# A change to a kernel

A Trainium2 kernel in raw Bass. Each change is traced through the code before it is run; then its result is given, and at the end why.

## The inputs

From the reference program:

~~~python
kernel_name = 'mk_gnn_resnorm_d2_gnn_r32_7a3b46'
~~~

The reference program's inputs, by name, type and shape:

~~~text
x: float32 [50000, 256]
src: int32 [25000]
dst: int32 [25000]
edge_attr_256: float32 [25000, 256]
L0_gnn_W_conv: float32 [4, 256, 256]
L0_gnn_b_conv: float32 [4, 256]
L0_gnn_W_edge: float32 [4, 256, 256]
L0_gnn_b_edge: float32 [4, 256]
L0_gnn_gamma: float32 [4, 256]
L0_gnn_beta: float32 [4, 256]
L1_gnn_W: float32 [256, 256]
L1_gnn_M: float32 [256, 256]
~~~

## The kernel

This version passes the check below. Parts that the changes do not touch are left out, as marked.

~~~python
from contextlib import ExitStack
import concourse.bass as bass
from concourse import mybir
ALU = mybir.AluOpType
ACT = mybir.ActivationFunctionType
F32 = mybir.dt.float32
I32 = mybir.dt.int32
U8 = mybir.dt.uint8
P = 128
D = 256
H = D // P
QUAD = 4
SLOTS = 4
N = 50000
E = 25000
LAYERS = 4
EPS = 1e-5
CHUNKS = -(-E // P)
EP = CHUNKS * P
EGROUPS = CHUNKS // QUAD
CH = CHUNKS // 2
NGROUPS = -(-N // (P * QUAD))
# ... lines 23 to 31 left out
def over_groups(eng, first, last, step):
    g = first
    while g < last and (g < SLOTS or g % SLOTS):
        step(*place(g))
        g += 1
    rounds = (last - g) // SLOTS
    if rounds > 0:
        with eng.Fori(g // SLOTS, g // SLOTS + rounds) as k:
            for q in range(SLOTS):
                step(k, q)
        g += SLOTS * rounds
    while g < last:
        step(*place(g))
        g += 1
def place(g):
    return g // SLOTS, g % SLOTS
def ahead(k, q, by=1):
    turn, q = (q + by) // SLOTS, (q + by) % SLOTS
    return (k + turn if turn > 0 else k - -turn if turn < 0 else k), q
def behind(k, q, by=1):
    return ahead(k, q, -by)
def number(k, q):
    return SLOTS * k + q, q % 2, SLOTS // 2 * k + q // 2
def starts(k, q, groups):
    return isinstance(k, int) and SLOTS * k + q < groups
def wait(eng, sem, value):
    if not isinstance(value, int) or value > 0:
        eng.wait_ge(sem, value)
def wait_alone(eng, sem, value, passed):
    wait(eng, sem, value)
    if not isinstance(value, int):
        eng.sem_inc(passed, 1)
def gnn_kernel(nc, x, src, dst, edge, w_conv, b_conv, w_edge, b_edge, gamma, beta, l1_w, l1_m, out):
    ctx = ExitStack()
    with ctx:
        def sb(name, shape, dt=F32):
            return ctx.enter_context(nc.sbuf_tensor(name, shape, dt))
        def sem(name):
            return ctx.enter_context(nc.semaphore(name))
        def slots(name, n=2):
            return [sem(f"{name}{i}") for i in range(n)]
        nodes = nc.dram_tensor("nodes", [NP, D], F32).ap()
        sums = nc.dram_tensor("sums", [SUMS, D], F32).ap()
        edge_t = nc.dram_tensor("edge_t", [EGROUPS, P, H * QUAD * P], F32).ap()
# ... lines 76 to 81 left out
        edge_v = edge.rearrange("(c p) f -> p c f", p=P)
# ... lines 83 to 90 left out
        be = sb("be", [P, LAYERS, H])
# ... lines 92 to 94 left out
        ident = sb("ident", [P, P])
# ... lines 96 to 115 left out
        stats = sb("stats", [P, H, NGROUPS, 6])
        mv = sb("mv", [P, H, 2])
        rstd = sb("rstd", [P, H])
        scale = sb("scale", [P, H])
        shift = sb("shift", [P, H])
        tmp = sb("tmp", [P, H])
        diag = sb("diag", [P, H, P])
        scale_row = sb("scale_row", [P, D])
# ... lines 124 to 130 stand in the diff
        mid = sb("mid", [P, 2, QUAD, D])
        res = sb("res", [P, 2, QUAD, D])
        drow = sb("drow", [P, 2, QUAD * P], I32)
        same = sb("same", [P, 2, QUAD, P])
        same_all = sb("same_all", [P, CHUNKS, P], U8)
        ln_stats = sb("ln_stats", [P, 2, QUAD, 6])
        ln_mv = sb("ln_mv", [P, 2, QUAD, 2])
        ln_std = sb("ln_std", [P, 2, QUAD])
# ... lines 139 to 151 stand in the diff
        raw_loaded = sem("raw_loaded")
        const_made = sem("const_made")
        prep = sem("prep")
        prep_pe = sem("prep_pe")
        links_made = sem("links_made")
        tables_stored = sem("tables_stored")
        stage_copied = sem("stage_copied")
        row_idx_loaded = sem("row_idx_loaded")
# ... lines 160 to 166 stand in the diff
        got_scaled = sem("got_scaled")
        msg_summed = sem("msg_summed")
        msg_made = sem("msg_made")
        e_turned = sem("e_turned")
        e_turned_out = sem("e_turned_out")
        e_product = sem("e_product")
        e_updated = sem("e_updated")
        sums_made = sem("sums_made")
        sums_out = sem("sums_out")
        sums_stored, e_stored = map(slots, ("sums_stored", "e_stored"))
# ... lines 177 to 182 left out
        rows_loaded, dn_got = slots("rows_loaded", SLOTS), slots("dn_got", SLOTS)
        nodes_stored, x_loaded = slots("nodes_stored"), slots("x_loaded")
# ... lines 185 to 190 left out
        back = sem("back")
        rows_out = sem("rows_out")
        ln = sem("ln")
        bn = sem("bn")
        bn_row = sem("bn_row")
# ... lines 196 to 201 stand in the diff
        steps = sem("row_steps")
        NS = (EGROUPS + 1) // 2, EGROUPS // 2
        ND = NGROUPS // 2
        NS4 = [len(range(q, EGROUPS, SLOTS)) for q in range(SLOTS)]
        ND4 = [len(range(q, NGROUPS, SLOTS)) for q in range(SLOTS)]
        SPARSE = LAYERS + 2
        LAST = LAYERS
        FINAL = LAYERS + 1
        BN_STEPS = 6
        LN_STEPS = 4
        def ln_read(d, k, q, ago=0):
            return LN_STEPS * (NGROUPS * (d - LAST) + SLOTS * k + q - ago) + 2
        block = ctx.enter_context(nc.Block())
        @block.sync
        def _(sp):
# ... lines 217 to 223 left out
            for to, of in ((bc, b_conv), (be, b_edge), (gam, gamma), (bet, beta)):
                sp.dma_start(to[:, :, :], of).then_inc(loaded, 16)
            sp.wait_ge(const_made, 4)
            sp.dma_start(row_of_v, zero_rows[:, :]).then_inc(tables_stored, 16)
            sp.dma_start(sums[ZERO:ZERO + P, :], res[:, 0, 0, :]).then_inc(tables_stored, 16)
            sp.wait_ge(tables_stored, 32)
            def sparse_load(s, k, q):
                g, p, i = number(k, q)
                u, v = NS[p] * s + i, NS4[q] * s + k
                if s == 0:
# ... lines 234 to 250 stand in the diff
                sp.dma_start(sums_v[:, bass.ds(g * QUAD, QUAD), :], res[:, p, :, :]).then_inc(sums_stored[p], 16)
                if s < LAYERS:
                    wait_alone(sp, e_updated, H * (EGROUPS * s + g + 1), sp_passed)
                    sp.dma_start(edge_t[bass.ds(g, 1), :, :].rearrange("o p f -> (o p) f"),
                                 tout[:, p, :, :].rearrange("p h j -> p (h j)")).then_inc(e_stored[p], 16)
            def dense_load(d, k, q):
                g, p, i = number(k, q)
                wait_alone(sp, turned, NGROUPS * d + g - SLOTS + 1, sp_passed)
                if d == FINAL:
                    wait_alone(sp, ln, ln_read(d, k, q, SLOTS), sp_passed)
                table = x_v if d == 0 else nodes_v
                sp.dma_start(rows[:, q, :, :], table[:, bass.ds(g * QUAD, QUAD), :]).then_inc(rows_loaded[q], 16)
            def input_load(k, q):
                g, p, i = number(k, q)
                wait_alone(sp, ln, ln_read(LAST, k, q, 2), sp_passed)
                sp.dma_start(ein[:, p, :].rearrange("p (t f) -> p t f", f=D),
                             x_v[:, bass.ds(g * QUAD, QUAD), :]).then_inc(x_loaded[p], 16)
            def dense_store(d, k, q):
                g, p, i = number(k, q)
                if d < LAST:
                    wait_alone(sp, rows_out, NGROUPS * d + g + 1, sp_passed)
                else:
                    wait_alone(sp, ln_out, NGROUPS * (d - LAST) + g + 1, sp_passed)
                table = out_v if d == FINAL else nodes_v
                sp.dma_start(table[:, bass.ds(g * QUAD, QUAD), :], res[:, p, :, :]).then_inc(nodes_stored[p], 16)
            for s in range(SPARSE):
                if s > 0:
# ... lines 278 to 291 stand in the diff
                sp.dma_start(run_last[:, :, :], edges[:, :, P - 1, :]).then_inc(runs_loaded, 16)
                sp.dma_start(run_first[:, :, :], edges[:, :, 0, :]).then_inc(runs_loaded, 16)
                if s > 0:
                    for p in range(2):
                        sp.wait_ge(nodes_stored[p], 16 * ND * s)
                else:
                    for p in range(2):
                        sp.wait_ge(rows_scattered[p], 16 * QUAD * NS[p])
                    sp.dma_start(row_idx[:, :], row_of_v).then_inc(row_idx_loaded, 16)
                for g in range(SLOTS - 1):
                    dense_load(s, *place(g))
# ... lines 303 to 318 left out
                for p in range(2):
                    sp.wait_ge(nodes_stored[p], 16 * ND * (s + 1))
        @block.gpsimd
        def _(pool):
            nc.gpsimd.memset(ones[:, :], 1.0).then_inc(const_made, 1)
            nc.gpsimd.memset(res[:, 0, :, :], 0.0).then_inc(const_made, 1)
# ... lines 325 to 334 left out
            pool.wait_ge(prep, 10)
# ... lines 336 to 342 left out
            for s in range(SPARSE):
# ... lines 344 to 355 left out
                def sparse_step(k, q):
# ... lines 357 to 359 left out
                def sparse_gather(k, q):
# ... lines 361 to 363 left out
                    nc.gpsimd.tensor_copy(idx[:, q, :], src_i[:, bass.ds(g * QUAD, QUAD)]).then_inc(idx_staged, 1)
                    wait_alone(pool, idx_staged, (EGROUPS + NGROUPS) * s + g + 1, pool_passed)
                    if s < FINAL:
                        wait_alone(pool, msg_made, EGROUPS * s + g - SLOTS + 1, pool_passed)
                    else:
                        wait_alone(pool, seg_turned, g - SLOTS + 1, pool_passed)
                    for c in range(QUAD):
                        gather(x if s == 0 else nodes, idx[:, q, c:c + 1], got[:, q, c, :], sp_got[q])
                if s > 0:
                    for p in range(2):
                        pool.wait_ge(nodes_stored[p], 16 * ND * s)
                else:
                    pool.wait_ge(prep, 10)
# ... lines 377 to 381 left out
                for q in range(SLOTS):
                    pool.wait_ge(sp_got[q], 16 * QUAD * NS4[q] * (s + 1))
                def dense_gather(k, q):
# ... lines 385 to 387 left out
                    nc.gpsimd.tensor_copy(idx[:, q, :], row_idx[:, bass.ds(g * QUAD, QUAD)]).then_inc(idx_staged, 1)
                    wait_alone(pool, idx_staged, (EGROUPS + NGROUPS) * s + EGROUPS + g + 1, pool_passed)
                    if s < FINAL:
                        wait_alone(pool, turned, NGROUPS * s + g - SLOTS + 1, pool_passed)
                    else:
                        wait_alone(pool, ln, ln_read(s, k, q, SLOTS), pool_passed)
# ... lines 394 to 396 left out
                for p in range(2):
                    pool.wait_ge(sums_stored[p], 16 * NS[p] * (s + 1))
                pool.wait_ge(runs_stored, 16 * (s + 1))
                over_groups(pool, 0, NGROUPS, dense_gather)
                for q in range(SLOTS):
                    pool.wait_ge(dn_got[q], 16 * QUAD * ND4[q] * (s + 1))
        @block.tensor
        def _(pe):
            pe.wait_ge(prep, 1)
            pe.wait_ge(const_made, 8)
            for i, ps in enumerate((ps_in, ps_agg, ps_out)):
                for h in range(2):
                    last = nc.tensor.transpose(ps[:, 0, h * CH:(h + 1) * CH], rawf[:, i, h, :], ident[0:CH, 0:CH])
            last.then_inc(prep_pe, 1)
            pe.wait_ge(prep, 2)
            nc.tensor.matmul(ps_back[:, 0, 0:CHUNKS], sel_last[:, :], dcol[:, :], start=True, stop=True)
# ... lines 413 to 436 stand in the diff
                    g, p, i = number(k, q)
# ... lines 438 to 444 stand in the diff
                            last = nc.tensor.matmul(ps_out[:, ho, :], we[:, s, h, ho * P:(ho + 1) * P], src_t[:, h, :],
                                                    start=(h == 0), stop=(h == H - 1))
                        last.then_inc(e_product, 1)
                def sum_messages(k, q):
                    g, p, i = number(k, q)
                    pe.wait_ge(same_made, EGROUPS * s + g + 1)
                    pe.wait_ge(msg_made, EGROUPS * s + g + 1)
                    wait(pe, sums_out, EGROUPS * s + g)
                    for c in range(QUAD):
                        last = nc.tensor.matmul(as_rows(ps_agg)[:, c, :], same[:, p, c, :], mid[:, p, c, :],
# ... lines 455 to 469 stand in the diff
                    g, p, i = number(k, q)
                    u, v = NS[p] * s + i, NS4[q] * s + k
                    pe.wait_ge(sp_got[q], 16 * QUAD * (v + 1))
                    pe.wait_ge(same_made, EGROUPS * s + g + 1)
                    wait(pe, seg_turned_out, H * g)
                    for c in range(QUAD):
                        for h in range(H):
                            last = nc.tensor.matmul(ps_in[:, h, c * P:(c + 1) * P], got[:, q, c, h * P:(h + 1) * P],
                                                    same[:, p, c, :], start=True, stop=True)
                    last.then_inc(seg_turned, 1)
                def times_m(k, q):
                    g, p, i = number(k, q)
                    pe.wait_ge(seg_turned_out, H * (g + 1))
                    wait(pe, sums_out, EGROUPS * s + g)
# ... lines 484 to 487 left out
                    last.then_inc(sums_made, 1)
                def step(k, q):
                    sum_turned(k, q)
                    times_m(*behind(k, q))
# ... lines 492 to 494 left out
            def runs(s):
                pe.wait_ge(runs_loaded, 32 * (s + 1))
                pe.wait_ge(links_made, 2)
                pe.wait_ge(sums_out, EGROUPS * (s + 1))
# ... lines 499 to 504 left out
            def dense(d):
                wl = min(d, LAYERS - 1)
                def turn_in(k, q):
# ... lines 508 to 510 left out
                    wait(pe, scaled, H * (NGROUPS * d + g))
# ... lines 512 to 515 left out
                    if d < FINAL:
                        pe.wait_ge(dn_got[q], 16 * QUAD * (v + 1))
                        wait(pe, added, H * (NGROUPS * d + g))
# ... lines 519 to 523 left out
                def main(k, q):
                    g, p, i = number(k, q)
                    G = NGROUPS * d + g
                    if d < FINAL:
                        pe.wait_ge(added, H * (G + 1))
                        for ho in range(H):
                            wait(pe, activated, H * G - H + 1 + ho)
# ... lines 531 to 534 left out
                    else:
                        pe.wait_ge(scaled, H * (G + 1))
                        wait(pe, ln, ln_read(d, k, q, 2) - 1)
# ... lines 538 to 542 left out
                def turn_back(k, q):
                    g, p, i = number(k, q)
                    pe.wait_ge(activated, H * (NGROUPS * d + g + 1))
                    if d < LAST:
                        wait(pe, rows_out, NGROUPS * d + g)
                    else:
                        wait(pe, ln, ln_read(d, k, q, 1))
# ... lines 550 to 554 left out
                def step(k, q):
                    turn_in(*ahead(k, q))
                    main(k, q)
                    if d < FINAL and not starts(k, q, 1):
                        turn_back(*behind(k, q))
                end = NGROUPS - 1
                turn_in(0, 0)
                over_groups(pe, 0, end, step)
                main(*place(end))
                if d < FINAL:
                    turn_back(*place(end - 1))
                    turn_back(*place(end))
            for s in range(SPARSE):
                sparse_final() if s == FINAL else sparse(s)
                runs(s)
                dense(s)
                if s < LAYERS:
                    pe.wait_ge(bn, BN_STEPS * (s + 1))
                    for h in range(H):
                        last = nc.tensor.matmul(ps_back[:, 0, h * P:(h + 1) * P], ones[:, :], diag[:, h, :],
                                                start=True, stop=True)
                    last.then_inc(bn_row, 1)
                    pe.wait_ge(bn_row_out, s + 1)
# ... lines 578 to 617 stand in the diff
                        act.wait_ge(seg_turned, g + 1)
                        wait(act, sums_made, EGROUPS * s + g - 1)
# ... lines 620 to 632 stand in the diff
                    g, p, i = number(k, q)
                    G = NGROUPS * d + g
                    act.wait_ge(turned, G + 1)
                    for h in range(H):
                        if d == FINAL:
                            wait(act, product, H * NGROUPS * FINAL + g - 1)
                            nc.scalar.copy(tin[:, p, h, :], ps_in[:, h, :]).then_inc(scaled, 1)
                        else:
                            wait(act, product, H * (G - 1))
                            nc.scalar.activation(tin[:, p, h, :], ps_in[:, h, :], ACT.Identity,
                                                 bias=shift[:, h:h + 1], scale=scale[:, h:h + 1]).then_inc(scaled, 1)
                def activate(k, q):
                    g, p, i = number(k, q)
                    G = NGROUPS * d + g
                    for ho in range(H):
                        act.wait_ge(product, H * G + ho + 1)
                        if not starts(k, q, 2):
                            wait(act, back, G - 1)
                            if d < LAYERS:
                                wait(act, counted, H * (G - 1))
                        nc.scalar.activation(tout[:, p, ho, :], ps_out[:, ho, :], ACT.Relu,
                                             bias=bc[:, wl, ho:ho + 1]).then_inc(activated, 1)
                def deviations(k, q):
                    g, p, i = number(k, q)
                    g = NGROUPS * (d - LAST) + g
# ... lines 658 to 663 stand in the diff
                        deviations(*behind(k, q, 2))
                    if d == FINAL and not starts(k, q, 1):
# ... lines 666 to 671 stand in the diff
                elif d < FINAL:
                    act.wait_ge(bn, BN_STEPS * min(d, LAYERS))
                scale_in(0, 0)
                over_groups(act, 0, end, step)
# ... lines 676 to 683 stand in the diff
                    act.wait_ge(back, NGROUPS * s)
                    act.wait_ge(counted, H * NGROUPS * s)
                sparse(s)
                if s < LAYERS:
                    for p in range(2):
                        act.wait_ge(e_stored[p], 16 * NS[p] * (s + 1))
                dense(s)
                if s < LAYERS:
                    act.wait_ge(bn, BN_STEPS * s + 1)
                    nc.scalar.activation(bn_std[:, :], mv[:, :, 1], ACT.Sqrt, bias=eps[:, 0:1]).then_inc(bn_std_made, 1)
                    act.wait_ge(bn_row, s + 1)
                    nc.scalar.copy(scale_row[:, :], ps_back[:, 0, 0:D]).then_inc(bn_row_out, 1)
        @block.vector
        def _(dve):
            dve.wait_ge(raw_loaded, 48)
            nc.vector.tensor_copy(rawf[:, :, :, :], raw[:, :, :, :]).then_inc(prep, 1)
            dve.wait_ge(prep_pe, 1)
            nc.vector.tensor_copy(dcol[:, :], ps_in[:, 0, 0:CHUNKS]).then_inc(prep, 1)
            nc.vector.tensor_copy(src_i[:, :], ps_out[:, 0, 0:CHUNKS]).then_inc(prep, 1)
            nc.vector.tensor_copy(dnext[:, :], ps_agg[:, 0, 0:CHUNKS]).then_inc(prep, 1)
            nc.vector.memset(prev_last[:, 0:1], -1.0).then_inc(prep, 1)
            dve.wait_ge(prep_pe, 2)
            nc.vector.tensor_copy(prev_last[:, 1:CHUNKS], ps_back[:, 0, 0:CHUNKS - 1]).then_inc(prep, 1)
            nc.vector.tensor_copy(first_row[:, :], ps_back[0:CH, 1, 0:CHUNKS]).then_inc(prep, 1)
            dve.wait_ge(const_made, 8)
            nc.vector.tensor_copy(j_f[:, :], j_i[:, :]).then_inc(prep, 1)
            dve.wait_ge(prep, 8)
            nc.vector.tensor_tensor(flag[:, :], prev_last[:, :], dcol[:, :], ALU.is_equal).then_inc(steps, 1)
            nc.vector.tensor_tensor(span_f[:, :], span_i[:, :], j_f[:, :], ALU.subtract).then_inc(steps, 1)
            dve.wait_ge(steps, 2)
            nc.vector.tensor_tensor(span_f[:, :], span_f[:, :], flag[:, :], ALU.mult).then_inc(steps, 1)
            dve.wait_ge(steps, 3)
            nc.vector.tensor_tensor(row_i[:, :], span_f[:, :], j_f[:, :], ALU.add).then_inc(steps, 1)
            nc.vector.tensor_tensor(flag[:, :], dnext[:, :], dcol[:, :], ALU.is_equal).then_inc(steps, 1)
            dve.wait_ge(steps, 5)
            nc.vector.scalar_tensor_tensor(out=node_i[:, :], in0=flag[:, :], scalar=float(PAD_DST), in1=dcol[:, :],
                                           op0=ALU.mult, op1=ALU.add).then_inc(steps, 1)
# ... lines 721 to 723 left out
            nc.vector.memset(tmp[:, :], 0.0).then_inc(prep, 1)
            nc.vector.memset(mv[:, :, :], 0.0).then_inc(prep, 1)
            nc.vector.memset(scale[:, :], 1.0).then_inc(prep, 1)
            nc.vector.memset(shift[:, :], 0.0).then_inc(prep, 1)
            nc.vector.memset(eps[:, :], EPS).then_inc(prep, 1)
            dve.wait_ge(loaded, 16 * 8)
            dve.wait_ge(prep, 13)
            def sparse(s):
                def find_same(k, q):
                    g, p, i = number(k, q)
                    u, v = NS[p] * s + i, NS4[q] * s + k
                    if s < FINAL:
                        wait(dve, sums_made, EGROUPS * s + g - 1)
                    else:
                        wait(dve, seg_turned, g - 1)
                    kept = same_all[:, bass.ds(g * QUAD, QUAD), :]
# ... lines 740 to 742 left out
                    dve.wait_ge(drow_loaded[p], 16 * (u + 1))
                    nc.vector.tensor_tensor(
                        same[:, p, :, :], drow[:, p, :].rearrange("p (c j) -> p c j", c=QUAD),
                        dcol[:, bass.ds(g * QUAD, QUAD)].unsqueeze(2).to_broadcast([P, QUAD, P]),
                        ALU.is_equal).then_inc(same_made, 1)
                    dve.wait_ge(same_made, g + 1)
                    nc.vector.tensor_copy(kept, same[:, p, :, :]).then_inc(same_kept, 1)
# ... lines 750 to 759 stand in the diff
                    g, p, i = number(k, q)
                    u, v = NS[p] * s + i, NS4[q] * s + k
# ... lines 762 to 770 stand in the diff
                                            scale_row[:, :].unsqueeze(1).to_broadcast([P, QUAD, D]),
# ... lines 772 to 793 stand in the diff
                dve.wait_ge(runs_product, s + 1)
                dve.wait_ge(runs_loaded, 32 * (s + 1))
                if s > 0:
# ... lines 797 to 824 stand in the diff
                    G = NGROUPS * d + g
                    for h in range(H):
                        dve.wait_ge(scaled, H * G + h + 1)
                        nc.vector.tensor_tensor(tin[:, p, h, :], ps_agg[:, h, :], tin[:, p, h, :],
                                                ALU.add).then_inc(added, 1)
                def count(k, q, full):
                    g, p, i = number(k, q)
                    G = NGROUPS * d + g
                    for h in range(H):
                        dve.wait_ge(activated, H * G + h + 1)
                        to = stats[:, h, bass.ds(g, 1), :].rearrange("p o s -> p (o s)")
                        if full:
                            of = tout[:, p, h, :]
                        else:
                            of = tout[:, p, h, :].rearrange("p (t j) -> p t j", j=P)[:, :, 0:P - 1]
                        nc.vector.bn_stats(to, of).then_inc(counted, 1)
                def copy_rows(k, q):
                    g, p, i = number(k, q)
                    u, v = ND * d + i, ND4[q] * d + k
                    dve.wait_ge(back, NGROUPS * d + g + 1)
                    wait(dve, nodes_stored[p], 16 * u)
# ... lines 846 to 886 stand in the diff
                over_groups(dve, FULL, end, step(False))
                if d < LAYERS:
# ... lines 889 to 898 stand in the diff
                for h in range(H):
                    last = nc.vector.bn_aggr(mv[:, h, :], stats[:, h, :, :].rearrange("p g s -> p (g s)"))
                last.then_inc(bn, 1)
                dve.wait_ge(bn, done + 1)
                dve.wait_ge(bn_std_made, d + 1)
                nc.vector.reciprocal(rstd[:, :], bn_std[:, :]).then_inc(bn, 1)
                dve.wait_ge(bn, done + 2)
                nc.vector.tensor_tensor(scale[:, :], rstd[:, :], gam[:, d, :], ALU.mult).then_inc(bn, 1)
                dve.wait_ge(bn, done + 3)
                nc.vector.tensor_tensor(tmp[:, :], mv[:, :, 0], scale[:, :], ALU.mult).then_inc(bn, 1)
                for h in range(H):
                    last = nc.vector.tensor_scalar(diag[:, h, :], ident[:, :], scale[:, h:h + 1], None, ALU.mult)
                last.then_inc(bn, 1)
                dve.wait_ge(bn, done + 5)
                nc.vector.tensor_tensor(shift[:, :], bet[:, d, :], tmp[:, :], ALU.subtract).then_inc(bn, 1)
# ... lines 914 to 920 left out
def kernel(x, src, dst, edge_attr_256, L0_gnn_W_conv, L0_gnn_b_conv, L0_gnn_W_edge, L0_gnn_b_edge, L0_gnn_gamma,
# ... lines 922 to 925 left out
    def pad(a, rows, value=0):
# ... lines 927 to 950 left out
    got = run_bass_kernel_spmd(nc, [feeds], core_ids=[0])
    return got.results[0]["out_nodes"][0:N]
~~~

## The check

Each version is built for the chip and then run in the instruction-level simulator with its race detector on. The run must end, and the outputs must be finite and agree with the reference within bounds. A version can fail by a data race, a semaphore race, a deadlock, NaN or inf, wrong values, a read of memory that it has not written, or a refusal by the build. The simulator fills memory that was never written with NaN and refuses most reads of bytes that still belong to an earlier tile.

## Change 1, to the kernel above

~~~diff
--- before.py
+++ after.py
@@ -124,7 +124,7 @@
         idx = sb("idx", [P, SLOTS, QUAD], I32)
         row_idx = sb("row_idx", [P, TILES], I32)
         got = sb("got", [P, SLOTS, QUAD, D])
-        ein = sb("ein", [P, 2, QUAD * D])
+        ein = sb("ein", [P, SLOTS, QUAD * D])
         rows = sb("rows", [P, SLOTS, QUAD, D])
         tin = sb("tin", [P, 2, H, QUAD * P])
         tout = sb("tout", [P, 2, H, QUAD * P])
@@ -139,13 +139,19 @@
         eps = sb("eps", [P, 1])
         bn_std = sb("bn_std", [P, H])
         ln_rstd = sb("ln_rstd", [P, 2, QUAD])
+        ln_bias = sb("ln_bias", [P, 2, QUAD])
         run_last = sb("run_last", [CH, 2, D])
         run_first = sb("run_first", [CH, 2, D])
         run_sum = sb("run_sum", [CH, 2, D])
+        def ln_input(d, q):
+            if d < FINAL or q < 2:
+                return mid[:, q % 2, :, :]
+            return tout[:, q - 2, :, :].rearrange("p h (k f) -> p (h k) f", f=D)
         def bank2(name):
             return ctx.enter_context(nc.psum_tensor(name, [P, H, QUAD * P], F32))
         ps_in, ps_agg, ps_out, ps_back = (bank2(n) for n in ("ps_in", "ps_agg", "ps_out", "ps_back"))
         ps_final = ps_out, ps_back
+        ps_edges = ps_in, ps_back
         def as_rows(ps):
             return ps[:, :, :].rearrange("p h (k f) -> p (h k) f", f=D)
         loaded = sem("loaded")
@@ -160,7 +166,7 @@
         idx_staged = sem("idx_staged")
         rows_scattered = slots("rows_scattered")
         sp_got = slots("sp_got", SLOTS)
-        e_loaded, drow_loaded = map(slots, ("e_loaded", "drow_loaded"))
+        e_loaded, drow_loaded = slots("e_loaded", SLOTS), slots("drow_loaded")
         e_shifted = sem("e_shifted")
         same_made = sem("same_made")
         same_kept = sem("same_kept")
@@ -196,6 +202,7 @@
         bn_row_out = sem("bn_row_out")
         ln_rstd_made = sem("ln_rstd_made")
         ln_std_made = sem("ln_std_made")
+        ln_factored = sem("ln_factored")
         ln_out = sem("ln_out")
         sp_passed, pool_passed, dve_passed = sem("sp_passed"), sem("pool_passed"), sem("dve_passed")
         bn_std_made = sem("bn_std_made")
@@ -234,17 +241,17 @@
                     wait_alone(sp, same_made, g - 1, sp_passed)
                     sp.dma_start(drow[:, p, :], dst_groups[bass.ds(g, 1), :].to_broadcast([P, QUAD * P])).then_inc(
                         drow_loaded[p], 16)
-                    if not starts(k, q, 2):
-                        wait_alone(sp, e_turned, g - 1, sp_passed)
-                        wait_alone(sp, msg_summed, g - 1, sp_passed)
-                    sp.dma_start(ein[:, p, :].rearrange("p (c f) -> p c f", f=D),
-                                 edge_v[:, bass.ds(g * QUAD, QUAD), :]).then_inc(e_loaded[p], 16)
+                    if not starts(k, q, SLOTS):
+                        wait_alone(sp, e_turned, g - SLOTS + 1, sp_passed)
+                        wait_alone(sp, msg_summed, g - SLOTS + 1, sp_passed)
+                    sp.dma_start(ein[:, q, :].rearrange("p (c f) -> p c f", f=D),
+                                 edge_v[:, bass.ds(g * QUAD, QUAD), :]).then_inc(e_loaded[q], 16)
                 elif s < FINAL:
-                    wait_alone(sp, e_shifted, EGROUPS * (s - 1) + g - 1, sp_passed)
+                    wait_alone(sp, e_shifted, EGROUPS * (s - 1) + g - SLOTS + 1, sp_passed)
                     if s <= LAYERS - 1:
-                        wait_alone(sp, e_product, H * (EGROUPS * s + g - 1), sp_passed)
-                    sp.dma_start(ein[:, p, :],
-                                 edge_t[bass.ds(g, 1), :, :].rearrange("o p f -> (o p) f")).then_inc(e_loaded[p], 16)
+                        wait_alone(sp, e_product, H * (EGROUPS * s + g - SLOTS + 1), sp_passed)
+                    sp.dma_start(ein[:, q, :],
+                                 edge_t[bass.ds(g, 1), :, :].rearrange("o p f -> (o p) f")).then_inc(e_loaded[q], 16)
             def sparse_store(s, k, q):
                 g, p, i = number(k, q)
                 wait_alone(sp, sums_out, EGROUPS * s + g + 1, sp_passed)
@@ -278,14 +285,15 @@
                     if s <= LAYERS:
                         for p in range(2):
                             sp.wait_ge(e_stored[p], 16 * NS[p] * s)
-                sparse_load(s, 0, 0)
+                for g in range(2):
+                    sparse_load(s, *place(g))
                 def sparse_step(k, q):
-                    sparse_load(s, *ahead(k, q))
+                    sparse_load(s, *ahead(k, q, 2))
                     if not starts(k, q, 1):
                         sparse_store(s, *behind(k, q))
-                over_groups(sp, 0, EGROUPS - 1, sparse_step)
-                sparse_store(s, *place(EGROUPS - 2))
-                sparse_store(s, *place(EGROUPS - 1))
+                over_groups(sp, 0, EGROUPS - 2, sparse_step)
+                for g in range(EGROUPS - 3, EGROUPS):
+                    sparse_store(s, *place(g))
                 for p in range(2):
                     sp.wait_ge(sums_stored[p], 16 * NS[p] * (s + 1))
                 edges = sums[0:EP, :].rearrange("(h q p) f -> q h p f", h=2, q=CH)
@@ -413,24 +421,25 @@
             nc.tensor.matmul(ps_back[:, 1, 0:CHUNKS], sel_first[:, :], dcol[:, :], start=True,
                              stop=True).then_inc(prep_pe, 1)
             pe.wait_ge(loaded, 16 * 8)
+            pe.wait_ge(prep, 8)
             def sparse(s):
                 def turn_edges(k, q):
                     g, p, i = number(k, q)
                     u, v = NS[p] * s + i, NS4[q] * s + k
                     if s == 0:
-                        pe.wait_ge(e_loaded[p], 16 * (u + 1))
-                        wait(pe, e_turned_out, H * g)
+                        pe.wait_ge(e_loaded[q], 16 * (v + 1))
+                        wait(pe, e_turned_out, H * (g - 1))
                         for h in range(H):
                             for c in range(QUAD):
                                 last = nc.tensor.transpose(
-                                    ps_in[:, h, c * P:(c + 1) * P],
-                                    ein[:, p, c * D + h * P:c * D + (h + 1) * P], ident[:, :])
+                                    ps_edges[p][:, h, c * P:(c + 1) * P],
+                                    ein[:, q, c * D + h * P:c * D + (h + 1) * P], ident[:, :])
                     else:
                         pe.wait_ge(e_shifted, EGROUPS * (s - 1) + g + 1)
-                        wait(pe, msg_summed, EGROUPS * s + g)
+                        wait(pe, msg_summed, EGROUPS * s + g - 1)
                         for c in range(QUAD):
                             for h in range(H):
-                                last = nc.tensor.transpose(as_rows(ps_in)[:, c, h * P:(h + 1) * P],
+                                last = nc.tensor.transpose(as_rows(ps_edges[p])[:, c, h * P:(h + 1) * P],
                                                            tin[:, p, h, c * P:(c + 1) * P], ident[:, :])
                     last.then_inc(e_turned, 1)
                 def update_edges(k, q):
@@ -438,7 +447,7 @@
                     G = EGROUPS * s + g
                     if s == 0:
                         pe.wait_ge(e_turned_out, H * (g + 1))
-                    src_t = tin[:, p, :, :] if s == 0 else ein[:, p, :].rearrange("p (h j) -> p h j", h=H)
+                    src_t = tin[:, p, :, :] if s == 0 else ein[:, q, :].rearrange("p (h j) -> p h j", h=H)
                     for ho in range(H):
                         wait(pe, e_updated, H * G - H + 1 + ho)
                         for h in range(H):
@@ -455,15 +464,14 @@
                                                 start=True, stop=True)
                     last.then_inc(sums_made, 1)
                 def step(k, q):
-                    turn_edges(k, q)
-                    if s == 0:
-                        sum_messages(k, q)
+                    if not (isinstance(k, int) and SLOTS * k + q == EGROUPS - 1):
+                        turn_edges(*ahead(k, q))
+                    if s < LAYERS:
                         update_edges(k, q)
-                    else:
-                        if s < LAYERS:
-                            update_edges(k, q)
-                        sum_messages(k, q)
-                over_groups(pe, 0, EGROUPS, step)
+                    sum_messages(k, q)
+                turn_edges(0, 0)
+                over_groups(pe, 0, EGROUPS - 1, step)
+                step(*place(EGROUPS - 1))
             def sparse_final():
                 s = FINAL
                 def sum_turned(k, q):
@@ -578,40 +586,37 @@
         @block.scalar
         def _(act):
             def sparse(s):
+                def messages(k, q):
+                    g, p, i = number(k, q)
+                    act.wait_ge(msg_summed, EGROUPS * s + g + 1)
+                    wait(act, sums_made, EGROUPS * s + g - 1)
+                    nc.scalar.activation(mid[:, p, :, :], got[:, q, :, :], ACT.Relu).then_inc(msg_made, 1)
+                def updates(k, q):
+                    g, p, i = number(k, q)
+                    for ho in range(H):
+                        act.wait_ge(e_product, H * (EGROUPS * s + g) + ho + 1)
+                        wait(act, e_stored[p], 16 * (NS[p] * s + i))
+                        nc.scalar.activation(tout[:, p, ho, :], ps_out[:, ho, :], ACT.Relu,
+                                             bias=be[:, s, ho:ho + 1]).then_inc(e_updated, 1)
+                def results(k, q):
+                    g, p, i = number(k, q)
+                    act.wait_ge(sums_made, EGROUPS * s + g + 1)
+                    wait(act, sums_stored[p], 16 * (NS[p] * s + i))
+                    nc.scalar.copy(res[:, p, :, :], as_rows(ps_agg)).then_inc(sums_out, 1)
+                def edges_out(k, q):
+                    g, p, i = number(k, q)
+                    for h in range(H):
+                        act.wait_ge(e_turned, g + 1)
+                        wait(act, e_product, H * (g - 1))
+                        nc.scalar.copy(tin[:, p, h, :], ps_edges[p][:, h, :]).then_inc(e_turned_out, 1)
                 def step(k, q):
-                    g, p, i = number(k, q)
-                    u, v = NS[p] * s + i, NS4[q] * s + k
-                    G = EGROUPS * s + g
-                    def messages():
-                        act.wait_ge(msg_summed, G + 1)
-                        wait(act, sums_made, G - 1)
-                        nc.scalar.activation(mid[:, p, :, :], got[:, q, :, :], ACT.Relu).then_inc(msg_made, 1)
-                    def updates():
-                        for ho in range(H):
-                            act.wait_ge(e_product, H * G + ho + 1)
-                            wait(act, e_stored[p], 16 * u)
-                            nc.scalar.activation(tout[:, p, ho, :], ps_out[:, ho, :], ACT.Relu,
-                                                 bias=be[:, s, ho:ho + 1]).then_inc(e_updated, 1)
-                    def results():
-                        act.wait_ge(sums_made, G + 1)
-                        wait(act, sums_stored[p], 16 * u)
-                        nc.scalar.copy(res[:, p, :, :], as_rows(ps_agg)).then_inc(sums_out, 1)
-                    if s == FINAL:
-                        results()
-                        return
-                    if s == 0:
-                        for h in range(H):
-                            act.wait_ge(e_turned, G + 1)
-                            wait(act, e_product, H * (G - 1))
-                            nc.scalar.copy(tin[:, p, h, :], ps_in[:, h, :]).then_inc(e_turned_out, 1)
-                        messages()
-                        results()
-                        updates()
-                    else:
-                        messages()
-                        if s < LAYERS:
-                            updates()
-                        results()
+                    if s == 0 and not (isinstance(k, int) and SLOTS * k + q == EGROUPS - 1):
+                        edges_out(*ahead(k, q))
+                    messages(k, q)
+                    if not starts(k, q, 1):
+                        results(*behind(k, q))
+                    if s < LAYERS:
+                        updates(k, q)
                 def turned_sums(k, q):
                     g, p, i = number(k, q)
                     for h in range(H):
@@ -620,13 +625,16 @@
                         nc.scalar.copy(tin[:, p, h, :], ps_in[:, h, :]).then_inc(seg_turned_out, 1)
                 def final_step(k, q):
                     turned_sums(k, q)
-                    step(*behind(k, q))
+                    results(*behind(k, q))
                 if s == FINAL:
                     turned_sums(0, 0)
                     over_groups(act, 1, EGROUPS, final_step)
+                else:
+                    if s == 0:
+                        edges_out(0, 0)
+                    over_groups(act, 0, EGROUPS - 1, step)
                     step(*place(EGROUPS - 1))
-                else:
-                    over_groups(act, 0, EGROUPS, step)
+                results(*place(EGROUPS - 1))
             def dense(d):
                 wl = min(d, LAYERS - 1)
                 def scale_in(k, q):
@@ -658,6 +666,15 @@
                     act.wait_ge(ln, LN_STEPS * (g + 1))
                     nc.scalar.activation(ln_std[:, p, :], ln_mv[:, p, :, 1], ACT.Sqrt, bias=eps[:, 0:1]).then_inc(
                         ln_std_made, 1)
+                def ln_rows(k, q):
+                    g, p, i = number(k, q)
+                    g = NGROUPS * (d - LAST) + g
+                    act.wait_ge(ln_factored, g + 1)
+                    wait(act, nodes_stored[p], 16 * (ND * d + i))
+                    for t in range(QUAD):
+                        last = nc.scalar.activation(res[:, p, t, :], ln_input(d, q)[:, t, :], ACT.Identity,
+                                                    bias=ln_bias[:, p, t:t + 1], scale=ln_rstd[:, p, t:t + 1])
+                    last.then_inc(ln_out, 1)
                 def step(k, q):
                     scale_in(*ahead(k, q))
                     if d == LAST and not starts(k, q, 2):
@@ -666,6 +683,8 @@
                         deviations(*behind(k, q))
                     if d < FINAL:
                         activate(k, q)
+                    if d >= LAST and not starts(k, q, 2):
+                        ln_rows(*behind(k, q, 2))
                 end = NGROUPS - 1
                 if d == 0:
                     act.wait_ge(prep, 13)
@@ -676,8 +695,10 @@
                 if d < FINAL:
                     activate(*place(end))
                 if d >= LAST:
-                    for g in range(end - (2 if d == LAST else 1), end + 1):
-                        deviations(*place(g))
+                    for g in range(end - 2, end + 1):
+                        if d == LAST or g > end - 2:
+                            deviations(*place(g))
+                        ln_rows(*place(g))
             act.wait_ge(loaded, 16 * 8)
             for s in range(SPARSE):
                 if 0 < s < LAYERS:
@@ -750,10 +771,10 @@
                 def shift_edges(k, q):
                     g, p, i = number(k, q)
                     u, v = NS[p] * s + i, NS4[q] * s + k
-                    dve.wait_ge(e_loaded[p], 16 * (u + 1))
+                    dve.wait_ge(e_loaded[q], 16 * (v + 1))
                     wait(dve, e_turned, EGROUPS * s + g - 1)
                     for h in range(H):
-                        last = nc.vector.tensor_scalar(tin[:, p, h, :], ein[:, p, h * QUAD * P:(h + 1) * QUAD * P],
+                        last = nc.vector.tensor_scalar(tin[:, p, h, :], ein[:, q, h * QUAD * P:(h + 1) * QUAD * P],
                                                        shift[:, h:h + 1], None, ALU.add)
                     last.then_inc(e_shifted, 1)
                 def messages(k, q):
@@ -762,9 +783,9 @@
                     G = EGROUPS * s + g
                     dve.wait_ge(sp_got[q], 16 * QUAD * (v + 1))
                     if s == 0:
-                        dve.wait_ge(e_loaded[p], 16 * (u + 1))
+                        dve.wait_ge(e_loaded[q], 16 * (v + 1))
                         nc.vector.tensor_tensor(got[:, q, :, :], got[:, q, :, :],
-                                                ein[:, p, :].rearrange("p (c f) -> p c f", f=D),
+                                                ein[:, q, :].rearrange("p (c f) -> p c f", f=D),
                                                 ALU.add).then_inc(msg_summed, 1)
                         return
                     nc.vector.tensor_tensor(got[:, q, :, :], got[:, q, :, :],
@@ -772,22 +793,24 @@
                                             ALU.mult).then_inc(got_scaled, 1)
                     dve.wait_ge(got_scaled, G - EGROUPS + 1)
                     dve.wait_ge(e_turned, G + 1)
-                    nc.vector.tensor_tensor(got[:, q, :, :], as_rows(ps_in), got[:, q, :, :],
+                    nc.vector.tensor_tensor(got[:, q, :, :], as_rows(ps_edges[p]), got[:, q, :, :],
                                             ALU.add).then_inc(msg_summed, 1)
                 def step(k, q):
                     if s < FINAL:
                         messages(k, q)
-                    if 0 < s < FINAL:
-                        shift_edges(*ahead(k, q))
+                    if 0 < s < FINAL and not (isinstance(k, int) and SLOTS * k + q == EGROUPS - 2):
+                        shift_edges(*ahead(k, q, 2))
                     find_same(*ahead(k, q))
                 if s > 0:
                     dve.wait_ge(same_kept, EGROUPS)
                 if 0 < s < FINAL:
                     dve.wait_ge(bn_row_out, s if s < LAYERS else LAYERS)
-                    shift_edges(0, 0)
+                    for g in range(2):
+                        shift_edges(*place(g))
                 find_same(0, 0)
                 end = EGROUPS - 1
-                over_groups(dve, 0, end, step)
+                over_groups(dve, 0, end - 1, step)
+                step(*place(end - 1))
                 if s < FINAL:
                     messages(*place(end))
             def runs(s):
@@ -797,28 +820,26 @@
                     dve.wait_ge(runs_stored, 16 * s)
                 nc.vector.tensor_tensor(run_sum[:, :, :], ps_agg[0:CH, :, 0:D], run_first[:, :, :],
                                         ALU.add).then_inc(runs_summed, 1)
-            def ln_variance(d, k, q):
+            def ln_variance(d, k, q, of):
                 p = q % 2
                 done = ln_read(d, k, q)
                 dve.wait_ge(ln, done)
                 for t in range(QUAD):
-                    last = nc.vector.bn_stats(ln_stats[:, p, t, :], mid[:, p, t, :])
+                    last = nc.vector.bn_stats(ln_stats[:, p, t, :], of[:, t, :])
                 last.then_inc(ln, 1)
                 wait_alone(dve, ln, done + 1, dve_passed)
                 for t in range(QUAD):
                     last = nc.vector.bn_aggr(ln_mv[:, p, t, :], ln_stats[:, p, t, :])
                 last.then_inc(ln, 1)
-            def ln_rows(d, k, q):
+            def ln_factors(d, k, q):
                 g, p, i = number(k, q)
                 g = NGROUPS * (d - LAST) + g
                 dve.wait_ge(ln_std_made, g + 1)
+                wait(dve, ln_out, g - 1)
                 nc.vector.reciprocal(ln_rstd[:, p, :], ln_std[:, p, :]).then_inc(ln_rstd_made, 1)
                 dve.wait_ge(ln_rstd_made, g + 1)
-                wait(dve, nodes_stored[p], 16 * (ND * d + i))
-                for t in range(QUAD):
-                    last = nc.vector.tensor_scalar(res[:, p, t, :], mid[:, p, t, :], ln_mv[:, p, t, 0:1],
-                                                   ln_rstd[:, p, t:t + 1], ALU.subtract, ALU.mult)
-                last.then_inc(ln_out, 1)
+                nc.vector.scalar_tensor_tensor(out=ln_bias[:, p, :], in0=ln_mv[:, p, :, 0], scalar=-1.0,
+                                               in1=ln_rstd[:, p, :], op0=ALU.mult, op1=ALU.mult).then_inc(ln_factored, 1)
             def dense(d):
                 def add_sums(k, q):
                     g, p, i = number(k, q)
@@ -846,41 +867,41 @@
                     nc.vector.tensor_copy(res[:, p, :, :], as_rows(ps_back)).then_inc(rows_out, 1)
                 def last_conv_rows(k, q):
                     g, p, i = number(k, q)
-                    wait(dve, ln_out, NGROUPS * (d - LAST) + g - 1)
+                    wait(dve, ln_out, g - 1)
                     dve.wait_ge(x_loaded[p], 16 * (i + 1))
                     dve.wait_ge(back, NGROUPS * d + g + 1)
                     nc.vector.scalar_tensor_tensor(
                         out=mid[:, p, :, :], in0=ein[:, p, :].rearrange("p (t f) -> p t f", f=D), scalar=2.0,
                         in1=as_rows(ps_back), op0=ALU.mult, op1=ALU.add).then_inc(ln, 2)
-                    ln_variance(d, k, q)
+                    ln_variance(d, k, q, mid[:, p, :, :])
                 def final_rows(k, q):
                     g, p, i = number(k, q)
                     u, v = ND * d + i, ND4[q] * d + k
-                    wait(dve, ln_out, NGROUPS * (d - LAST) + g - 1)
+                    to = ln_input(d, q)
+                    wait(dve, ln_out, NGROUPS * (d - LAST) + g - SLOTS + 1)
                     dve.wait_ge(dn_got[q], 16 * QUAD * (v + 1))
                     dve.wait_ge(product, H * NGROUPS * FINAL + g + 1)
-                    nc.vector.tensor_tensor(mid[:, p, :, :], as_rows(ps_final[p]), got[:, q, :, :],
-                                            ALU.add).then_inc(ln, 1)
+                    nc.vector.tensor_tensor(to, as_rows(ps_final[p]), got[:, q, :, :], ALU.add).then_inc(ln, 1)
                     dve.wait_ge(ln, ln_read(d, k, q) - 1)
-                    nc.vector.scalar_tensor_tensor(out=mid[:, p, :, :], in0=mid[:, p, :, :], scalar=0.0,
-                                                   in1=rows[:, q, :, :], op0=ALU.max, op1=ALU.add).then_inc(ln, 1)
-                    ln_variance(d, k, q)
+                    nc.vector.scalar_tensor_tensor(out=to, in0=to, scalar=0.0, in1=rows[:, q, :, :],
+                                                   op0=ALU.max, op1=ALU.add).then_inc(ln, 1)
+                    ln_variance(d, k, q, to)
                     if not starts(k, q, 1):
-                        ln_rows(d, *behind(k, q))
+                        ln_factors(d, *behind(k, q))
                 def step(full):
                     def run(k, q):
                         add_sums(*ahead(k, q))
                         if d < LAYERS:
                             count(k, q, full)
                         if d == LAST and not starts(k, q, 2):
-                            ln_rows(d, *behind(k, q, 2))
+                            ln_factors(d, *behind(k, q, 2))
                         if not starts(k, q, 1):
                             (copy_rows if d < LAST else last_conv_rows)(*behind(k, q))
                     return run
                 end = NGROUPS - 1
                 if d == FINAL:
                     over_groups(dve, 0, NGROUPS, final_rows)
-                    ln_rows(d, *place(end))
+                    ln_factors(d, *place(end))
                     return
                 add_sums(0, 0)
                 over_groups(dve, 0, FULL, step(True))
@@ -889,10 +910,10 @@
                     count(*place(end), False)
                 for g in (end - 1, end):
                     if d == LAST:
-                        ln_rows(d, *place(g - 1))
+                        ln_factors(d, *place(g - 1))
                     (copy_rows if d < LAST else last_conv_rows)(*place(g))
                 if d == LAST:
-                    ln_rows(d, *place(end))
+                    ln_factors(d, *place(end))
             def batch_norm(d):
                 done = BN_STEPS * d
                 dve.wait_ge(counted, H * NGROUPS * (d + 1))
~~~

### Trace

1. Hunks in order.
- `ein` goes from 2 to SLOTS slots.
- `ln_bias`, `ln_input` (mid for q<2, tout for q>=2 in FINAL) and `ps_edges = ps_in, ps_back` are new.
- `e_loaded` gets four semaphores; `ln_factored` is new.
- SP loads edges two groups ahead into slot q; the stores get a tail of three.
- PE waits `prep` 8, turns edges one group ahead and alternates banks.
- ACT is split into messages/updates/results/edges_out, with results one group late.
- ACT gets `ln_rows`, which writes `res`.
- DVE shifts two groups ahead, and makes `ln_factors` in place of `ln_rows`.

2. Constants: CHUNKS=196, EGROUPS=49, NGROUPS=98, NS=(25,24), NS4=(13,12,12,12), ND=49. `ein` grows by 8 KiB per partition; the printed big buffers are each 4 to 25 KiB, so space is not near the limit. PSUM is still four tensors of two banks.

3. SP loop bounds. The prologue loads 0 and 1. `over_groups(sp, 0, 47, ...)` runs 0..3, ten rounds for 4..43, then 44..46, so loads reach 48 and stores reach 45. The tail `range(46, 49)` stores the rest. Every group is met once.

4. Slot reuse of `ein`, s=0. Load 4 takes slot 0 and waits `e_turned` >= 1 and `msg_summed` >= 1, which are group 0's two readers. Load 30 waits 27, meaning groups up to 26. For s>=1, `e_shifted` 49(s-1)+g-3 and `e_product` H(49s+g-3) cover shift and product of g-4. Across layers, load 0 follows group 48 in slot 0, and the counts alone cover only group 45. SP has by then waited all `sums_stored`, and `sums_made`(48) follows `update_edges(48)` on PE, so the gap is closed. `e_loaded[q]` is waited at 16*(v+1), v=NS4[q]*s+k; a second load on a slot is issued only after its consumers passed.

5. `drow` keeps two slots while loads run two ahead. Load g waits `same_made` >= g-1, so `find_same(g-2)` has read slot p. At SP step 0, load 2 needs `find_same(0)`, which is in DVE's prologue. At step g, load g+2 needs `find_same(g)`, done in DVE step g-1 after `messages(g-1)`; that needs `sums_made` g-1, whose result copy needs `sums_stored` only of older groups. No cycle.

6. Are the two edge banks free? `turn_edges(1)` at s=0 writes `ps_back`, which the prologue matmuls filled. DVE reads it for `prev_last` and `first_row` (prep 6 and 7); `pe.wait_ge(prep, 8)` comes after both. For s>=1 PE has passed `bn_row_out` s, so the row copy is over, and `copy_rows` came before the bn steps that PE waited on. Within a layer, group g waits `msg_summed` 49s+g-1, or `e_turned_out` H(g-1) at s=0: group g-2, same bank, has been read. Afterwards `turn_back` writes `ps_back`; PE has waited all `msg_made` (and at s=0 all `e_turned_out`), so the last readers are done.

7. PE and ACT order at s=0, middle g=20. PE: turn(21), update(20), sum(20). ACT: edges_out(21), messages(20), results(19), updates(20). Turn(21) needs edges_out(19), from ACT step 18. ACT's edges_out(21) needs turn(21), and `e_product` 40, meaning update(19). Update(20) needs edges_out(20) from step 19 and updates(19). Results(19) needs sum(19), issued before turn(21). Sum(20) needs messages(20) and results(19). Each dependence points to earlier work. At group 48 the guard skips the turn, step(48) gives results(47), and the appended `results` gives 48, which sum(48) does not need beforehand. For FINAL, `final_step` covers results 0..47 and the same last line gives 48.

8. DVE at s>=1. Prologue shifts 0 and 1. Step g does messages(g), shift(g+2), find_same(g+1). Shift(g+2) overwrites tin[p] and waits `e_turned` 49s+g+1, so turn(g) has read it; messages(g) already needed that. Its load is at SP step g, needing `e_shifted` through g-2, update(g-2) and before it store(g-2). Store(g-2) needs results(g-2) in ACT step g-1, which needs messages(g-1), already issued. Step(46) shifts 48; `step(*place(47))` skips the shift. Update reads `ein[:, q]` after `e_shifted`, itself after `e_loaded`. Closed.

9. LAST layer normalisation. DVE run(g): add_sums(g+1), ln_factors(g-2), last_conv_rows(g-1). ACT step(g): scale_in(g+1), deviations(g-2), activate(g), ln_rows(g-2). For g=50: factors(48) waits `ln_out` 47, i.e. rows(46), from ACT step 48; conv(49) waits `ln_out` 48, i.e. rows(47), step 49, which needs factors(47) from run(49). No cycle. `ln_rstd` and `ln_bias` slots are freed by that same `ln_out` wait. `ln_mv` of g-2 is consumed before variance(g) writes it.

10. Tail of LAST: run(96) leaves factors(94) and conv(95). ACT then does dev(95), rows(95), dev(96), rows(96), dev(97), rows(97). DVE: factors(95), conv(96) with `ln_out` 95 from rows(94), factors(96), conv(97) with 96 from rows(95), factors(97). It ends.

11. FINAL uses four inputs. final_rows(g) waits `ln_out` 98+g-3: rows(g-4) is done, same slot. At g=0 that is 95, while mid[0] was last read by LAST's rows(96), needing 97. Is this open? The next wait, `dn_got`, comes from Pool gathers issued after all `nodes_stored` of LAST, stored after `ln_out` 98; closed. For q>=2, tout's last reader is LAST's `turn_back`; `product` of FINAL is later on PE. The view merges h (stride 512) and k (stride 256), contiguous [P,4,256].

12. FINAL timing: factors(g-1) in final_rows(g) needs dev(g-1) in ACT step g and rows(g-3) in step g-1; rows(g-3) needs factors(g-3) from final_rows(g-2). Tail: step(96) gives dev(95), rows(94); then rows(95), dev(96), rows(96), dev(97), rows(97). factors(97) needs `ln_out` 194, rows(95). The dense SP loop is left out (303 to 318). A store of g with loads up to g+3 would suffice for rows(g), which needs scale_in(g+3).

13. `res` is now written by ACT: `nodes_stored[p]` at 16*(ND*d+i) frees g-2's store. The sums stores of the same buffer ended before Pool's dense gathers, hence before ACT's `ln_factored`. SP stores on `ln_out`, incremented after the fourth activation.

14. Values and operands: `ln_bias` = -mean*rstd, and Identity gives x*rstd - mean*rstd. The Trainium skill's ScalarE page gives func(scale*in+bias) with [128,1] pointer operands, which these are. DVE waits `ln_rstd_made` before reading the reciprocal, as the skill's VectorE page requires for a same-engine read-after-write.

15. Weighing: no counter is short and no cycle was found. The riskiest new access is PE's write of `ps_back` in the sparse phase; `pe.wait_ge(prep, 8)`, `bn_row_out` and `msg_summed` g-1 (at s=0 `e_turned_out` H(g-1)) close it. The remainder of doubt lies in the unseen dense SP loop. The forecast is a pass.

Verdict before the run: it passes the check (chance of passing: 85 in 100).

### Result

The version passed the check.

## Why change 1 passed

A near version failed with a data race:

~~~text
PsumBankConflict: PSUM bank conflict (core 0): PE WRITE(ps_back) and the earlier DVE READ(ps_back) both use PSUM bank 6, partitions 0-31, and nothing orders them: the earlier instruction is DVE instruction #6 and engine PE is only synchronized with DVE instructions through #2.
Prior Instruction I-11540 : DVE TensorCopy wait:S[prep_pe]>=2 out=[dt.float32@prev_last_set+1:[[196, 128], [1, 195]]] in=[dt.float32@ps_back_set:[[1024, 128], [1, 195]]]  update:S[prep]++1
[cut]
~~~

From that version to this one:

~~~diff
--- before.py
+++ after.py
@@ -422,4 +422,5 @@
                              stop=True).then_inc(prep_pe, 1)
             pe.wait_ge(loaded, 16 * 8)
+            pe.wait_ge(prep, 8)
             def sparse(s):
                 def turn_edges(k, q):
~~~

The easiest place to break is the first write of `ps_back` as an edge buffer. With `ps_edges = ps_in, ps_back`, `turn_edges(1)` at s = 0 transposes into `ps_back`. Its own waits do not help: `e_loaded[1]` concerns `ein`, and `wait(pe, e_turned_out, H * (g - 1))` has value 0 at g = 1, so nothing is emitted. `step(0)` issues this turn ahead, before update or sum, so no later handshake reaches it.

DVE still reads `ps_back` for `prev_last` and `first_row`. Its prologue first increments `prep` in the order rawf, dcol, src_i, dnext, the memset of `prev_last`, prev_last, first_row, j_f. PE's earlier `pe.wait_ge(prep, 2)` covers only the first two. The near version lacks the added line, and its message says this: PE is synchronized through DVE #2, while #6, I-11540, the copy into `prev_last`, reads bank 6. The message names the PE write only as `WRITE(ps_back)`; that it is `turn_edges(1)` is likely. `pe.wait_ge(prep, 8)` puts these eight increments before the sparse work, so both `ps_back` reads are finished.

The rule comes from the message, and the PSUM page agrees: two engines on one bank and quadrant must be ordered, and the hardware does not arbitrate. Later turns into `ps_back` within a layer are held by `msg_summed` at 49s+g-1, or by `e_turned_out` at s = 0; the first one of each later layer is held by PE's wait on `bn_row_out`.

The trace in hindsight. The forecast was right. Step 6 decided it: it asks whether both edge banks are free, lists `prev_last` and `first_row` as "prep 6 and 7" and closes with `pe.wait_ge(prep, 8)`, which is the line the near version lacks. Recounts agree: SP loads reach 48 and stores 45 before the tail; LAST's conv(97) needs `ln_out` 96; FINAL's factors(97) needs `ln_out` 194. Step 12 rested on the left-out dense SP loop with "would suffice"; the pass settles that doubt for the simulator run, as it does step 2's unsummed space for the build.

To carry over. When a change gives a PSUM tensor a second, earlier use, list the readers left over from the prologue and check that the writing engine waits for the last of them; a loop's slot wait that evaluates to 0 on the first trip orders nothing.
